# A change to a kernel

A Trainium2 kernel in Tile for eight cores. Each change is traced through the code before it is run; then its result is given, and at the end why.

## The inputs

From the reference program:

~~~python
kernel_name = 'mk_flamingo_gated_d1_seqx_r2_0164e8'
~~~

The reference program's inputs, by name, type and shape, before any split over the cores:

~~~text
x: bfloat16 [4, 2048, 512]
ctx_768: bfloat16 [4, 77, 384]
g_xattn: bfloat16 [1]
g_ffn: bfloat16 [1]
L0_xattn_Wq: bfloat16 [512, 1024]
L0_xattn_Wk: bfloat16 [384, 1024]
L0_xattn_Wv: bfloat16 [384, 1024]
L0_xattn_Wo: bfloat16 [1024, 512]
L0_xattn_bo: bfloat16 [512]
L0_ffn_W: bfloat16 [8, 512, 512]
L0_ffn_b: bfloat16 [8, 512]
L0_ffn_logits: bfloat16 [8]
L0_ffn_u: bfloat16 [8]
~~~

## The kernel

This version passes the check below.

~~~python
import math
from concourse import bass, mybir
from concourse.libnrt import ArmIdentity
from concourse.masks import make_identity
from concourse.kernels.custom_comms.operand import get_peer_info
ACT = mybir.ActivationFunctionType
ALU = mybir.AluOpType
AX = mybir.AxisListType
ENG = mybir.EngineType
BF = mybir.dt.bfloat16
F32 = mybir.dt.float32
U32 = mybir.dt.uint32
H, DH, J = 16, 64, 77
D, CD, ID = 512, 384, 1024
NT = 8
PW = 2 * J
UW = 8 * J
VS = 128 + PW
EPS = 1e-5
SCALE = 0.125
N_ARMS = 128
XG = (2, 2, 4)
HB = 2 * PW
SHARED = (3, 4, 5, 6, 7)
def input_shard_spec():
    return {
        "x": (("core_a", "core_b"), "hbm", None),
        "ctx_768": (("core_a", "core_b"), None, None),
        "L0_xattn_Wq": (None, "hbm"),
        "L0_xattn_Wk": (None, "hbm"),
        "L0_xattn_Wv": (None, "hbm"),
        "L0_xattn_Wo": ("hbm", None),
    }
def _root_table():
    arms = [ArmIdentity(k, n=N_ARMS) for k in range(N_ARMS)]
    return {(a.node_id_4, a.logical): a.pa for a in arms}
def kernel(tc, ins, outs):
    nc = tc.nc
    ins = {k: (v[:] if len(v.shape) == 1 else v[tuple([slice(None)] * len(v.shape))]) for k, v in ins.items()}
    x, ctx = ins["x"], ins["ctx_768"]
    out = outs[0][:, :, :].flatten_outer_dims()
    xin = x.flatten_outer_dims().rearrange("(t p) d -> p t d", p=128)
    roots = _root_table()
    with (
        tc.sbuf_pool(name="const", bufs=1) as cp,
        tc.sbuf_pool(name="stat", bufs=6) as sp,
        tc.sbuf_pool(name="work", bufs=3) as wp,
        tc.psum_pool(name="psS", bufs=2) as psS,
        tc.psum_pool(name="psT", bufs=2) as psT,
        tc.psum_pool(name="psM", bufs=2) as psM,
        tc.collective(replica_groups=[list(range(8))],
                      shared_outs=[(recv := cp.tile([128, 7, NT, D], BF, name="recv"))[:],
                                   (aoth := cp.tile([128, 4, UW + 2], BF, name="aoth"))[:],
                                   (both := cp.tile([128, 5, D], BF, name="both"))[:]], sems=NT + 11) as cc,
        tc.manual_schedule(engines={ENG.PE, ENG.Activation, ENG.DVE, ENG.Pool}),
    ):
        ys = cp.tile([128, NT, D], BF, name="ys")
        x_t = [cp.tile([128, n, D], BF, name=f"xg{i}") for i, n in enumerate(XG)]
        x_sb = [x_t[i][:, j, :] for i, n in enumerate(XG) for j in range(n)]
        ctx_sb = cp.tile([J, CD], BF, name="ctx")
        wk = cp.tile([128, 3, 512], BF, name="wk")
        wq = [cp.tile([128, 4, 256], BF, name=f"wq{i}") for i in range(2)]
        wv = cp.tile([128, 3, 512], BF, name="wv")
        wo = cp.tile([128, 4, D], BF, name="wo")
        wf = cp.tile([128, 4, D], BF, name="wf")
        wfc = cp.tile([128, 4, D], BF, name="wfc")
        bf_bc = cp.tile([128, D], BF, name="bf_bc")
        bo_sb = cp.tile([1, D], BF, name="bo_sb")
        g_sb = cp.tile([128, 2], BF, name="g_sb")
        lu = cp.tile([1, 2, 8], BF, name="lu")
        def xload(i):
            t0 = sum(XG[:i])
            (nc.scalar if i == 2 else nc.sync).dma_start(x_t[i][:], xin[:, t0:t0 + XG[i], :])
        nc.scalar.dma_start(ctx_sb[:], ctx[0])
        nc.scalar.preload_act_table_set("natural_log_exp_and_others")
        nc.scalar.dma_start(lu[:, 0, :], ins["L0_ffn_logits"].unsqueeze(0))
        nc.scalar.dma_start(lu[:, 1, :], ins["L0_ffn_u"].unsqueeze(0))
        for c0, c1 in ((0, 2), (2, 3)):
            nc.sync.dma_start(wk[:, c0:c1, :], ins["L0_xattn_Wk"].rearrange("(c p) n -> p c n", p=128)[:, c0:c1, :])
        for i in range(2):
            nc.sync.dma_start(wq[i][:], ins["L0_xattn_Wq"].rearrange("(c p) n -> p c n", p=128)
                              [:, :, i * 256:(i + 1) * 256])
        nc.sync.dma_start(g_sb[:, 0:1], ins["g_xattn"].partition_broadcast(128))
        nc.sync.dma_start(g_sb[:, 1:2], ins["g_ffn"].partition_broadcast(128))
        xload(0)
        nc.sync.dma_start(wv[:], ins["L0_xattn_Wv"].rearrange("(c p) n -> p c n", p=128))
        nc.sync.dma_start(bo_sb[:], ins["L0_xattn_bo"].unsqueeze(0))
        nc.sync.dma_start(wo[:], ins["L0_xattn_Wo"].rearrange("(c p) n -> p c n", p=128))
        xload(1)
        ident = cp.tile([128, 128], BF, name="ident")
        make_identity(nc, ident[:])
        kbd = cp.tile([128, 4, PW], BF, name="kbd")
        vz = cp.tile([128, 4 * VS], BF, name="vz")
        bown = cp.tile([128, 5, D], BF, name="bown")
        aown = cp.tile([128, 4, UW + 2], BF, name="aown")
        nc.gpsimd.memset(aown[:, :, UW:UW + 2], 1.0)
        ab, bb = [aown, aoth], [bown, both]
        wqT = cp.tile([128, 4, D], BF, name="wqT")
        xTs = [cp.tile([128, 4, 128], BF, name=f"xT{t}") for t in range(NT)]
        ctxT = cp.tile([128, 3, J], BF, name="ctxT")
        warm = cp.tile([128, 512], BF, name="warm")
        nc.vector.memset(warm[:].bitcast(U32), 0)
        epsb = cp.tile([128, 1], F32, name="epsb")
        nc.vector.memset(epsb[:], EPS)
        lnsc = cp.tile([128, 1], F32, name="lnsc")
        nc.vector.memset(lnsc[:], math.log(SCALE))
        nmean = cp.tile([128, 128], BF, name="nmean")
        nc.vector.memset(nmean[:], -1.0 / D)
        nc.vector.memset(kbd[:].bitcast(U32), 0)
        nc.vector.memset(vz[:].bitcast(U32), 0)
        NP = 4
        pbuf = []
        for i in range(NP):
            pb = cp.tile([128, 5 * 128], BF, name=f"pb{i}")
            nc.vector.memset(pb[:, UW:], 0.0)
            if i % 2 == 0:
                nc.vector.memset(pb[:, UW:UW + 1], 1.0)
            pbuf.append(pb)
        bsel = cp.tile([1, 128], BF, name="bsel")
        nc.vector.memset(bsel[:], 0.0)
        th = cp.tile([128, 2], F32, name="th")
        def gates(step):
            if step == 0:
                nc.scalar.activation(th[:], g_sb[:], ACT.Exp, scale=2.0)
                nc.gpsimd.tensor_scalar(th[:], th[:], 1.0, None, ALU.add)
            else:
                nc.vector.reciprocal(th[:], th[:])
                nc.gpsimd.tensor_scalar(th[:], th[:], -2.0, 1.0, ALU.mult, ALU.add)
                r = UW - 4 * 128
                nc.gpsimd.tensor_copy(bsel[:, r:r + 1], th[0:1, 0:1])
        sel = cp.tile([1, 64], F32, name="sel")
        lmax, lsum, gum, z, mx = sel[:, 0:1], sel[:, 1:2], sel[:, 8:16], sel[:, 16:24], sel[:, 24:32]
        ex = sel[:, 32:40]
        idx = cp.tile([1, 8], U32, name="idx")
        def expert(step):
            if step == 0:
                nc.vector.tensor_reduce(lmax, lu[:, 0, :], AX.X, ALU.max)
                nc.gpsimd.tensor_tensor(z, lu[:, 0, :], lmax.to_broadcast([1, 8]), ALU.subtract)
            elif step == 1:
                nc.scalar.activation(gum, lu[:, 1, :], ACT.Ln)
                nc.scalar.activation(ex, z, ACT.Exp)
                nc.scalar.activation(gum, gum, ACT.Ln, scale=-1.0)
            elif step == 2:
                nc.vector.tensor_reduce(lsum, ex, AX.X, ALU.add)
            elif step == 3:
                nc.scalar.activation(lsum, lsum, ACT.Ln)
                nc.gpsimd.tensor_tensor(z, z, lsum.to_broadcast([1, 8]), ALU.subtract)
                nc.gpsimd.tensor_tensor(z, z, gum, ALU.subtract)
            else:
                nc.vector.max(mx, z)
                nc.vector.max_index(idx[:], mx, z)
                e = nc.sync.value_load(idx[0:1, 0:1], min_val=0, max_val=7)
                nc.sync.dma_start(
                    wf[:], ins["L0_ffn_W"][bass.ds(e, 1), :, :].rearrange("o (c p) n -> p (o c) n", p=128))
                nc.sync.dma_start(
                    bf_bc[:], ins["L0_ffn_b"][bass.ds(e, 1), :].rearrange("o d -> (o d)").partition_broadcast(128))
        def warm_up(n):
            ps = psM.tile([128, 512], F32, tag="M", name="warm_ps")
            for _ in range(n):
                nc.tensor.matmul(ps[:], warm[:, 0:128], warm[:], start=True, stop=True)
        def stats(src, ag):
            st = sp.tile([128, 6], F32, tag="bst", name="bst")
            nc.vector.bn_stats(st[:], src)
            nc.vector.bn_aggr(ag, st[:])
        sx = cp.tile([128, NT], F32, name="sx")
        sxx = cp.tile([128, NT], F32, name="sxx")
        rs1 = cp.tile([128, NT], F32, name="rs1")
        junk = cp.tile([128, D], BF, name="junk")
        def ln1_sq(t):
            nc.scalar.activation(junk[:], x_sb[t], ACT.Square, accum_out=sxx[:, t:t + 1])
        def ln1_mean(t):
            s1 = sx[:, t:t + 1]
            nc.scalar.activation(s1, s_ps[t, 0][:, 1, HB:HB + 1], ACT.Square, scale=1.0 / D)
            nc.gpsimd.tensor_scalar(s1, s1, -1.0, EPS, ALU.mult, ALU.add)
        def ln1_rstd(t):
            rs = rs1[:, t:t + 1]
            nc.scalar.activation(rs, sxx[:, t:t + 1], ACT.Ln, bias=sx[:, t:t + 1], scale=1.0 / D)
            nc.scalar.activation(rs, rs, ACT.Exp, bias=lnsc[:], scale=-0.5)
        xT_ps = {}
        def xT(t):
            xT_ps[t] = psT.tile([128, 5, 128], BF, tag="T", name="xT_ps")
            for k in range(4):
                nc.tensor.transpose(xT_ps[t][:, k, :], x_sb[t][:, k * 128:(k + 1) * 128], ident[:])
        def xT_copy(t, eng=nc.scalar.copy):
            eng(xTs[t][:], xT_ps[t][:, 0:4, :])
        wm = cp.tile([128, 4], F32, name="wm")
        wm_ps = psS.tile([128, 2, 512], F32, tag="S", name="wm_ps")
        def wq_mean(j):
            for i in (2 * j, 2 * j + 1):
                for k in range(4):
                    nc.tensor.matmul(wm_ps[:, j, i:i + 1], wq[j][:, k, (i % 2) * 128:(i % 2 + 1) * 128],
                                     nmean[:, 0:1], start=k == 0, stop=k == 3)
            nc.vector.tensor_copy(wm[:, 2 * j:2 * j + 2], wm_ps[:, j, 2 * j:2 * j + 2])
        def wq_t(i):
            dst = wqT[:, i, :].rearrange("p (k r) -> p k r", k=4)
            for k0, k1 in ((0, 2), (2, 4)) if i == 3 else ((0, 4),):
                act = i % 2 and k0 == 0
                pool, tag = (psT, "T") if act else (psM, "M")
                ps = pool.tile([128, 5, 128], BF, tag=tag, name="wT_ps")
                for k in range(k0, k1):
                    nc.tensor.transpose(ps[:, k, :], wq[i // 2][:, k, (i % 2) * 128:(i % 2 + 1) * 128], ident[:])
                if act:
                    lo = nc.scalar.activation(dst[:, k0:k1], ps[:, k0:k1], ACT.Identity, bias=wm[:, i:i + 1])
                else:
                    hi = nc.vector.tensor_scalar(dst[:, k0:k1], ps[:, k0:k1], wm[:, i:i + 1], None, ALU.add)
            if i == 3:
                tc.declare_no_dep(hi.ins, lo.ins, reason="they use different columns")
        def afold(c):
            if c == 2:
                ps = [psM.tile([128, 512], F32, tag="M", name="a_ps") for _ in range(2)]
            else:
                a2 = psS.tile([128, 2, 512], F32, tag="S", name="a_ps")
                ps = [a2[:, 0, :], a2[:, 1, :]]
            for i in range(4):
                nc.tensor.matmul(ps[i // 2][:, (i % 2) * PW:(i % 2 + 1) * PW],
                                 wqT[:, i, c * 128:(c + 1) * 128], kbd[:, i, :], start=True, stop=True)
            lo = nc.scalar.copy(aown[:, c, 0:HB], ps[0][:, 0:HB])
            hi = nc.vector.tensor_copy(aown[:, c, HB:UW], ps[1][:, 0:HB])
            tc.declare_no_dep(hi.ins, lo.ins, reason="they use different banks and columns")
        def ctx_t():
            ct = psT.tile([128, 5, 128], BF, tag="T", name="cT_ps")
            for k in range(3):
                nc.tensor.transpose(ct[:, k, :J], ctx_sb[:, k * 128:(k + 1) * 128], ident[:J, :J])
            nc.vector.tensor_copy(ctxT[:], ct[:, 0:3, :J])
        def proj(w):
            ps = psT.tile([128, 320], F32, tag="T", name="kv_ps")
            for i in range(4):
                for k in range(3):
                    nc.tensor.matmul(ps[:, i * J:(i + 1) * J], w[:, k, i * 128:(i + 1) * 128],
                                     ctxT[:, k, :], start=k == 0, stop=k == 2)
            return ps[:, 0:4 * J].rearrange("p (i j) -> p i j", i=4)
        def kproj():
            src = proj(wk)
            lo = nc.scalar.copy(kbd[0:64, :, 0:J], src[0:64])
            hi = nc.vector.tensor_copy(kbd[64:128, :, J:PW], src[64:128])
            tc.declare_no_dep(hi.ins, lo.ins, reason="they use different partitions")
        def vz_copy(src):
            dst = vz[:].rearrange("p (i w) -> p i w", w=VS)
            lo = nc.scalar.mul(dst[0:64, :, 0:J], src[0:64], th[0:64, 0:1])
            hi = nc.vector.tensor_scalar(dst[64:128, :, J:PW], src[64:128], th[64:128, 0:1], None, ALU.mult)
            tc.declare_no_dep(hi.ins, lo.ins, reason="they use different partitions")
        def bfold(c):
            pool, tag = (psT, "T") if c % 2 else (psM, "M")
            ps = pool.tile([128, 512], F32, tag=tag, name="b_ps")
            prs = [i for i in (c - 1, c) if 0 <= i < 4]
            for n, i in enumerate(prs):
                w0 = i * 256 + (c - i) * 128
                nc.tensor.matmul(ps[:], vz[:, w0:w0 + 128], wo[:, i, :],
                                 start=n == 0, stop=n == len(prs) - 1 and c < 4)
            if c == 4:
                nc.tensor.matmul(ps[:], bsel[:], bo_sb[:], start=False, stop=True)
            if c in (0, 1, 3):
                nc.vector.tensor_copy(bown[:, c, :], ps[:])
            else:
                nc.scalar.copy(bown[:, c, :], ps[:])
        def swap(dst, src, sem):
            for arm in tc.SwitchCoreId([ENG.Pool], n=N_ARMS):
                pi = get_peer_info(arm.pa, roots[(arm.node_id_4, arm.logical ^ 1)])
                cc.remote_dma(dst[:], src[:], remote_sem=sem, pid=pi.peer_pid,
                              routing_id=pi.peer_routing_id, dma_engine_mask=pi.peer_dma_mask)
                back = get_peer_info(roots[(arm.node_id_4, arm.logical ^ 1)], arm.pa)
                cc.wait_inc(sem, bin(back.peer_dma_mask).count("1"), acquire=[dst[:]])
        s_ps, pes, sms, pbs, pts, o_ps, x2s, x2Ts, x2ps = {}, {}, {}, {}, {}, {}, {}, {}, {}
        def s_mm(t, u, ks=range(4)):
            if 0 in ks:
                s_ps[t, u] = psS.tile([128, 2, 512], F32, tag="S", name="s_ps")
            ps = s_ps[t, u]
            for k in ks:
                for b in range(2):
                    n = HB + 1 if (u, b) == (0, 1) else HB
                    nc.tensor.matmul(ps[:, b, 0:n], xTs[t][:, k, :], ab[u][:, k, b * HB:b * HB + n],
                                     start=k == 0, stop=False, skip_group_check=True)
        nms, p_ps = {}, {}
        def s_max(t, u):
            nm = nms[t, u] = sp.tile([128, 8], BF, tag="nm", name="nm")
            sv = s_ps[t, u][:, :, 0:2 * PW]
            nc.vector.tensor_reduce(nm[:], sv.rearrange("p b (h j) -> p b h j", j=J), AX.X, ALU.max,
                                    negate=True)
        def s_sub(t, u):
            for b in range(2):
                nc.tensor.matmul(s_ps[t, u][:, b, 0:2 * PW], ident[:],
                                 nms[t, u][:, 4 * b:4 * b + 4].unsqueeze(2).to_broadcast([128, 4, J]),
                                 start=False, stop=True, skip_group_check=True)
        diffs = {}
        def s_sub_dve(t, u):
            df = diffs[t, u] = wp.tile([128, UW], F32, tag="df", name="df")
            nc.vector.tensor_tensor(df[:].rearrange("p (b h j) -> p b h j", b=2, j=J),
                                    s_ps[t, u][:, :, 0:2 * PW].rearrange("p b (h j) -> p b h j", j=J),
                                    nms[t, u][:].rearrange("p (b h) -> p b h", b=2).unsqueeze(3)
                                    .to_broadcast([128, 2, 4, J]), ALU.add)
        def s_exp(t, u):
            pe = pes[t, u] = wp.tile([128, UW], BF, tag="pe", name="pe")
            if (t, u) in diffs:
                nc.scalar.activation(pe[:], diffs[t, u][:], ACT.Exp, scale=rs1[:, t:t + 1])
                return
            nc.scalar.activation(pe[:].rearrange("p (b n) -> p b n", b=2), s_ps[t, u][:, :, 0:2 * PW],
                                 ACT.Exp, scale=rs1[:, t:t + 1])
        def s_sum(t, u):
            sm = sms[t, u] = sp.tile([128, 8], F32, tag="sm", name="sm")
            nc.vector.tensor_reduce(sm[:], pes[t, u][:].rearrange("p (h j) -> p h j", j=J), AX.X, ALU.add)
        def s_rec(t, u):
            nc.vector.reciprocal(sms[t, u][:], sms[t, u][:])
        def s_norm(t, u):
            pb = pbs[t, u] = pbuf[2 * (t % 2) + u]
            eng = nc.vector if (t, u) in ((0, 1), (NT - 1, 1)) else nc.gpsimd
            n = 5 if (t, u) in ((0, 0), (NT - 1, 1)) or u == 0 and t in SHARED else 8
            lo = eng.tensor_tensor(pb[:, 0:n * J].rearrange("p (h j) -> p h j", j=J),
                                   pes[t, u][:, 0:n * J].rearrange("p (h j) -> p h j", j=J),
                                   sms[t, u][:, 0:n].unsqueeze(2).to_broadcast([128, n, J]), ALU.mult)
            if (t, u) in ((0, 0), (NT - 1, 1)):
                hi = (nc.vector if t == 0 else nc.gpsimd).tensor_tensor(pb[:, n * J:UW].rearrange("p (h j) -> p h j", j=J),
                                             pes[t, u][:, n * J:].rearrange("p (h j) -> p h j", j=J),
                                             sms[t, u][:, n:].unsqueeze(2).to_broadcast([128, 8 - n, J]), ALU.mult)
                tc.declare_no_dep(hi.ins, lo.ins, reason="they use different columns")
                return
            for h in range(n, 8):
                hi = nc.scalar.mul(pb[:, h * J:(h + 1) * J], pes[t, u][:, h * J:(h + 1) * J], sms[t, u][:, h:h + 1])
                tc.declare_no_dep(hi.ins, lo.ins, reason="they use different columns")
        def p_t(t, u):
            pt = psT.tile([128, 5, 128], BF, tag="T", name="pT_ps")
            for c in range(5):
                nc.tensor.transpose(pt[:, c, :], pbs[t, u][:, c * 128:(c + 1) * 128], ident[:])
            p_ps[t, u] = pt
        def p_copy(t, u, eng=nc.scalar.copy):
            pts[t, u] = wp.tile([128, 5, 128], BF, tag="pts", name="pts")
            eng(pts[t, u][:], p_ps[t, u][:])
        def out_last(u, b, cs):
            for c in cs:
                nc.tensor.matmul(o_ps[NT - 1][b][:, 0, 0:256], pts[NT - 1, u][:, c, :],
                                 bb[u][:, c, b * 256:b * 256 + 256], start=False, stop=u == 1 and c == 4,
                                 skip_group_check=True)
        def out_mm(t, u, cs=range(5)):
            if u == 0:
                o_ps[t] = psM.tile([128, 512], F32, tag="M", name="o_ps")
            for c in cs:
                nc.tensor.matmul(o_ps[t][:], pts[t, u][:, c, :], bb[u][:, c, :], start=u == 0 and c == 0,
                                 stop=u == 1 and c == 4)
        r2s, x1bs, f_ps = {}, {}, {}
        def resid(t):
            x2s[t] = wp.tile([128, D], BF, tag="x2", name="x1")
            nc.vector.tensor_tensor(x2s[t][:], o_ps[t][:], x_sb[t], ALU.add)
        ag2 = {}
        def ln2_stats(t):
            ag2[t] = sp.tile([128, 2], F32, tag="bag", name="bag")
            stats(x2s[t][:], ag2[t][:])
        def ln2_rstd(t):
            r = r2s[t] = sp.tile([128, 1], F32, tag="rs", name="rs")
            nc.scalar.activation(r[:], ag2[t][:, 1:2], ACT.Ln, bias=epsb[:])
            nc.scalar.activation(r[:], r[:], ACT.Exp, scale=-0.5)
        def add_bias(t):
            x1bs[t] = wp.tile([128, D], F32, tag="x1b", name="x1b")
            nc.gpsimd.tensor_tensor(x1bs[t][:], x2s[t][:], bf_bc[:], ALU.add)
        def x2_t(t):
            x2ps[t] = psT.tile([128, 5, 128], BF, tag="T", name="x2T_ps")
            for k in range(4):
                nc.tensor.transpose(x2ps[t][:, k, :], x2s[t][:, k * 128:(k + 1) * 128], ident[:])
        def x2_copy(t):
            x2Ts[t] = wp.tile([128, 4, 128], BF, tag="x2T", name="x2T")
            if t == 0:
                nc.vector.tensor_scalar(x2Ts[t][:], x2ps[t][:, 0:4, :], th[:, 1:2], None, ALU.mult)
            elif t < NT - 2:
                nc.scalar.mul(x2Ts[t][:], x2ps[t][:, 0:4, :], th[:, 1:2])
            else:
                nc.scalar.copy(x2Ts[t][:], x2ps[t][:, 0:4, :])
        def ffn_mm(t, ks=range(4)):
            if ks[0] == 0:
                f_ps[t] = psM.tile([128, 512], F32, tag="M", name="f_ps")
            for k in ks:
                nc.tensor.matmul(f_ps[t][:], x2Ts[t][:, k, :], (wfc if t < NT - 2 else wfs)[:, k, :], start=k == 0, stop=k == 3)
        def ffn_add(t):
            nc.vector.scalar_tensor_tensor(ys[:, t, :], f_ps[t][:], r2s[t][:, 0:1], x1bs[t][:], ALU.mult, ALU.add)
        rows = out[1024:, :].rearrange("(s t p) d -> p s t d", s=7, t=NT)
        def send(t):
            pairs = ((1, 2), (4, 6), (2, 4), (6, 8))
            parts = {NT - 3: pairs, NT - 2: pairs, NT - 1: pairs}
            first = {NT - 3: NT - 1, NT - 2: NT + 3, NT - 1: NT + 7}.get(t, t)
            groups = [(lo, hi, cc.sems[first + k]) for k, (lo, hi) in enumerate(parts.get(t, ((1, 8),)))]
            halves = (slice(0, 256), slice(256, 512)) if t == NT - 1 else (slice(0, 512),)
            for arm in tc.SwitchCoreId([ENG.Pool, ENG.SP], n=N_ARMS):
                r = arm.logical % 8
                root = roots[(arm.node_id_4, arm.logical - r)]
                if r:
                    pi = get_peer_info(arm.pa, root)
                    (sem,) = [g[2] for g in groups if g[0] <= r < g[1]]
                    for cols in halves:
                        cc.remote_dma(recv[:, r - 1, t, cols], ys[:, t, cols], remote_sem=sem,
                                      pid=pi.peer_pid, routing_id=pi.peer_routing_id,
                                      dma_engine_mask=pi.peer_dma_mask)
                else:
                    if t == 0:
                        cc.wait_entry_barrier(synchronizes=[recv[:]])
                    nc.sync.dma_start(out[t * 128:(t + 1) * 128, :], ys[:, t, :])
                    for lo, hi, sem in groups:
                        inc = 0
                        for s in range(lo, hi):
                            src = roots[(arm.node_id_4, arm.logical + s)]
                            inc += bin(get_peer_info(src, arm.pa).peer_dma_mask).count("1") * len(halves)
                        cc.wait_inc(sem, inc, acquire=[recv[:, lo - 1:hi - 1, t, :]])
                    for lo, hi, sem in groups:
                        nc.sync.dma_start(rows[:, lo - 1:hi - 1, t, :], recv[:, lo - 1:hi - 1, t, :])
        warm_up(6)
        ctx_t()
        warm_up(1)
        kproj()
        wq_mean(0)
        wq_t(0)
        wq_t(1)
        wq_mean(1)
        wq_t(2)
        wq_t(3)
        xT(0)
        xT_copy(0, nc.vector.tensor_copy)
        gates(0)
        for c in range(3):
            afold(c)
        gates(1)
        kv = proj(wv)
        afold(3)
        vz_copy(kv)
        swap(aoth, aown, cc.sems[NT - 3])
        s_mm(0, 0)
        ln1_mean(0)
        ln1_sq(0)
        ln1_rstd(0)
        xT(1)
        s_max(0, 0)
        xT_copy(1)
        expert(0)
        bfold(0)
        bfold(1)
        bfold(2)
        s_sub(0, 0)
        s_exp(0, 0)
        expert(1)
        s_sum(0, 0)
        s_rec(0, 0)
        s_norm(0, 0)
        expert(2)
        expert(3)
        bfold(3)
        bfold(4)
        swap(both, bown, cc.sems[NT - 2])
        s_mm(0, 1)
        xT(2)
        s_max(0, 1)
        s_sub_dve(0, 1)
        expert(4)
        xT_copy(2, nc.vector.tensor_copy)
        p_t(0, 0)
        p_copy(0, 0)
        s_mm(1, 0)
        s_exp(0, 1)
        s_max(1, 0)
        ln1_sq(1)
        ln1_mean(1)
        xload(2)
        wmean = cp.tile([128, D], BF, name="wmean")
        def wf_mean():
            ps = psM.tile([128, 512], F32, tag="M", name="wf_ps")
            for k in range(4):
                nc.tensor.matmul(ps[:], nmean[:], wf[:, k, :], start=k == 0, stop=k == 3)
            return ps
        def wf_mean_copy(ps):
            nc.vector.tensor_copy(wmean[:], ps[:])
        wfs = cp.tile([128, 4, D], BF, name="wfs")
        def wf_scale(k):
            nc.gpsimd.tensor_scalar(wfs[:, k, :], wfc[:, k, :], th[:, 1:2], None, ALU.mult)
        def wf_center(eng, ks):
            for k in ks:
                eng.tensor_tensor(wfc[:, k, :], wf[:, k, :], wmean[:], ALU.add)
        def do(f, t, *a):
            if 0 <= t < NT:
                f(t, *a)
        def last_resid(t, b):
            cols = slice(b * 256, b * 256 + 256)
            ps = psS.tile([128, 2, 512], F32, tag="S", name="o7_ps")
            o_ps.setdefault(t, []).append(ps)
            nc.tensor.matmul(ps[:, 0, 0:256], ident[:], x_sb[t][:, cols], start=True, stop=False,
                             skip_group_check=True)
        sq2 = cp.tile([128, 2], F32, name="sq2")
        def ln2_sums(t):
            nc.scalar.activation(junk[:], x2s[t][:], ACT.Copy, accum_out=sq2[:, 0:1])
            nc.scalar.activation(sq2[:, 0:1], sq2[:, 0:1], ACT.Square, scale=1.0 / D)
            nc.gpsimd.tensor_scalar(sq2[:, 0:1], sq2[:, 0:1], -1.0, EPS, ALU.mult, ALU.add)
            nc.scalar.activation(junk[:], x2s[t][:], ACT.Square, accum_out=sq2[:, 1:2])
            r = r2s[t] = sp.tile([128, 1], F32, tag="rs", name="rs")
            nc.scalar.activation(r[:], sq2[:, 1:2], ACT.Ln, bias=sq2[:, 0:1], scale=1.0 / D)
            nc.scalar.activation(r[:], r[:], ACT.Exp, scale=-0.5)
        def tail(t):
            x1 = x2s[t] = wp.tile([128, D], BF, tag="x2", name="x1")
            x1b = x1bs[t] = wp.tile([128, D], F32, tag="x1b", name="x1b")
            xt = x2Ts[t] = wp.tile([128, 4, 128], BF, tag="x2T", name="x2T")
            st = cp.tile([128, 2, 6], F32, name="bst7")
            ag2[t] = sp.tile([128, 2], F32, tag="bag", name="bag")
            half = [slice(0, 256), slice(256, 512)]
            out_last(1, 0, range(5))
            nc.scalar.copy(x1[:, half[0]], o_ps[t][0][:, 0, 0:256])
            out_last(1, 1, range(5))
            nc.vector.bn_stats(st[:, 0, :], x1[:, half[0]])
            nc.gpsimd.tensor_tensor(x1b[:, half[0]], x1[:, half[0]], bf_bc[:, half[0]], ALU.add)
            nc.scalar.copy(x1[:, half[1]], o_ps[t][1][:, 0, 0:256])
            fs = [psM.tile([128, 512], F32, tag="M", name="f_ps") for _ in range(2)]
            for b in range(2):
                ps = psT.tile([128, 5, 128], BF, tag="T", name="x2T_ps")
                for k in (2 * b, 2 * b + 1):
                    nc.tensor.transpose(ps[:, k, :], x1[:, k * 128:(k + 1) * 128], ident[:])
                if b:
                    nc.scalar.copy(xt[:, 2:4, :], ps[:, 2:4, :])
                else:
                    nc.vector.tensor_copy(xt[:, 0:2, :], ps[:, 0:2, :])
            nc.vector.bn_stats(st[:, 1, :], x1[:, half[1]])
            nc.vector.bn_aggr(ag2[t][:], st[:])
            nc.gpsimd.tensor_tensor(x1b[:, half[1]], x1[:, half[1]], bf_bc[:, half[1]], ALU.add)
            ln2_rstd(t)
            for ks in ((0, 1), (2, 3)):
                for b in range(2):
                    for k in ks:
                        nc.tensor.matmul(fs[b][:, 0:256], xt[:, k, :], wfs[:, k, half[b]],
                                         start=k == 0, stop=k == 3, skip_group_check=True)
            for b in range(2):
                nc.vector.scalar_tensor_tensor(ys[:, t, half[b]], fs[b][:, 0:256], r2s[t][:, 0:1],
                                               x1b[:, half[b]], ALU.mult, ALU.add)
            send(t)
        s_sum(0, 1)
        s_rec(0, 1)
        s_norm(0, 1)
        out_mm(0, 0)
        ln1_rstd(1)
        s_sub(1, 0)
        s_exp(1, 0)
        xT(3)
        s_mm(1, 1)
        s_sum(1, 0)
        s_rec(1, 0)
        s_norm(1, 0)
        p_t(0, 1)
        p_copy(0, 1)
        s_mm(2, 0)
        s_max(1, 1)
        s_sub_dve(1, 1)
        s_exp(1, 1)
        wps = wf_mean()
        p_t(1, 0)
        wf_mean_copy(wps)
        p_copy(1, 0, nc.vector.tensor_copy)
        ln1_mean(2)
        wf_center(nc.gpsimd, (2, 3))
        s_max(2, 0)
        s_sum(1, 1)
        out_mm(0, 1)
        resid(0)
        s_rec(1, 1)
        s_norm(1, 1)
        xT_copy(3)
        ln1_sq(2)
        ln1_rstd(2)
        nc.scalar.mul(bf_bc[:], bf_bc[:], th[:, 1:2])
        s_sub_dve(2, 0)
        out_mm(1, 0)
        s_mm(2, 1, range(2))
        x2_t(0)
        x2_copy(0)
        s_exp(2, 0)
        s_mm(2, 1, range(2, 4))
        xT(4)
        wf_center(nc.vector, (0, 1))
        s_sum(2, 0)
        s_rec(2, 0)
        s_norm(2, 0)
        add_bias(0)
        ln2_stats(0)
        p_t(1, 1)
        p_copy(1, 1)
        ffn_mm(0)
        xT_copy(4)
        ln1_sq(3)
        ln2_rstd(0)
        s_max(2, 1)
        s_sub_dve(2, 1)
        out_mm(1, 1)
        p_t(2, 0)
        p_copy(2, 0)
        resid(1)
        ffn_add(0)
        send(0)
        s_exp(2, 1)
        for t in range(2, NT - 1):
            s_mm(t + 1, 0, range(1 if t == 3 else 0, 4))
            ln1_mean(t + 1)
            if t > 6:
                resid(t - 1)
            s_sum(t, 1)
            s_rec(t, 1)
            s_norm(t, 1)
            add_bias(t - 1)
            s_max(t + 1, 0)
            s_sub_dve(t + 1, 0)
            if t == 3:
                ffn_add(1)
                send(1)
            ln2_stats(t - 1)
            out_mm(t, 0)
            ln1_rstd(t + 1)
            x2_t(t - 1)
            x2_copy(t - 1)
            s_exp(t + 1, 0)
            do(xT, t + 3)
            s_mm(t + 1, 1)
            s_sum(t + 1, 0)
            s_rec(t + 1, 0)
            p_t(t, 1)
            p_copy(t, 1)
            do(xT_copy, t + 3)
            last = t == NT - 2
            if last:
                ln2_rstd(t - 1)
            s_norm(t + 1, 0)
            if not last:
                ln2_rstd(t - 1)
            if t < 6:
                wf_scale(t - 2)
            ffn_mm(t - 1)
            s_max(t + 1, 1)
            if last:
                out_mm(t, 1)
                s_sub(t + 1, 1)
            else:
                s_sub_dve(t + 1, 1)
            if t > 5:
                ffn_add(t - 1)
                send(t - 1)
            if not last:
                out_mm(t, 1)
            if t == 2:
                s_mm(4, 0, range(1))
            if t < 6:
                resid(t)
            if not 3 <= t <= 5:
                s_exp(t + 1, 1)
            p_t(t + 1, 0)
            if last:
                resid(t)
            p_copy(t + 1, 0, nc.vector.tensor_copy if t == 2 or last else nc.scalar.copy)
            if 3 <= t <= 5:
                ffn_add(t - 1)
                send(t - 1)
                s_exp(t + 1, 1)
            do(ln1_sq, t + 2)
        t = NT - 1
        add_bias(t - 1)
        last_resid(t, 0)
        x2_t(t - 1)
        x2_copy(t - 1)
        last_resid(t, 1)
        for c in range(3):
            for b in range(2):
                out_last(0, b, (c,))
        s_sum(t, 1)
        s_rec(t, 1)
        s_norm(t, 1)
        ln2_sums(t - 1)
        ffn_mm(t - 1, range(3))
        p_t(t, 1)
        p_copy(t, 1, nc.vector.tensor_copy)
        ffn_mm(t - 1, range(3, 4))
        for c in range(3, 5):
            for b in range(2):
                out_last(0, b, (c,))
        ffn_add(t - 1)
        send(t - 1)
        tail(t)
~~~

## The check

Each version is built for the chip and then run in the instruction-level simulator with its race detector on. The run must end, and the outputs must be finite and agree with the reference within bounds. A version can fail by a data race, a semaphore race, a deadlock, NaN or inf, wrong values, a read of memory that it has not written, or a refusal by the build. The simulator fills memory that was never written with NaN and refuses most reads of bytes that still belong to an earlier tile. Tile gives a tile its slot at its first write; tiles of one tag take their slots in the order in which the code first writes them, while other ready work may be reordered; a deadlock over slots is found when the kernel is built.

## Change 1, to the kernel above

~~~diff
--- before.py
+++ after.py
@@ -168,13 +168,16 @@
         junk = cp.tile([128, D], BF, name="junk")
         def ln1_sq(t):
             nc.scalar.activation(junk[:], x_sb[t], ACT.Square, accum_out=sxx[:, t:t + 1])
-        def ln1_mean(t):
+        def ln1_mean(t, after=None):
             s1 = sx[:, t:t + 1]
             nc.scalar.activation(s1, s_ps[t, 0][:, 1, HB:HB + 1], ACT.Square, scale=1.0 / D)
-            nc.gpsimd.tensor_scalar(s1, s1, -1.0, EPS, ALU.mult, ALU.add)
+            if after:
+                after(t)
+            nc.gpsimd.tensor_scalar(s1, sxx[:, t:t + 1], 1.0 / D, s1, ALU.mult, ALU.subtract)
+            nc.gpsimd.tensor_scalar(s1, s1, 0.0, EPS, ALU.max, ALU.add)
         def ln1_rstd(t):
             rs = rs1[:, t:t + 1]
-            nc.scalar.activation(rs, sxx[:, t:t + 1], ACT.Ln, bias=sx[:, t:t + 1], scale=1.0 / D)
+            nc.scalar.activation(rs, sx[:, t:t + 1], ACT.Ln)
             nc.scalar.activation(rs, rs, ACT.Exp, bias=lnsc[:], scale=-0.5)
         xT_ps = {}
         def xT(t):
@@ -419,8 +422,7 @@
         vz_copy(kv)
         swap(aoth, aown, cc.sems[NT - 3])
         s_mm(0, 0)
-        ln1_mean(0)
-        ln1_sq(0)
+        ln1_mean(0, ln1_sq)
         ln1_rstd(0)
         xT(1)
         s_max(0, 0)
@@ -428,10 +430,10 @@
         expert(0)
         bfold(0)
         bfold(1)
-        bfold(2)
         s_sub(0, 0)
         s_exp(0, 0)
         expert(1)
+        bfold(2)
         s_sum(0, 0)
         s_rec(0, 0)
         s_norm(0, 0)
@@ -445,14 +447,13 @@
         s_max(0, 1)
         s_sub_dve(0, 1)
         expert(4)
-        xT_copy(2, nc.vector.tensor_copy)
         p_t(0, 0)
         p_copy(0, 0)
         s_mm(1, 0)
         s_exp(0, 1)
         s_max(1, 0)
-        ln1_sq(1)
-        ln1_mean(1)
+        xT_copy(2, nc.vector.tensor_copy)
+        ln1_mean(1, ln1_sq)
         xload(2)
         wmean = cp.tile([128, D], BF, name="wmean")
         def wf_mean():
@@ -481,10 +482,11 @@
         def ln2_sums(t):
             nc.scalar.activation(junk[:], x2s[t][:], ACT.Copy, accum_out=sq2[:, 0:1])
             nc.scalar.activation(sq2[:, 0:1], sq2[:, 0:1], ACT.Square, scale=1.0 / D)
-            nc.gpsimd.tensor_scalar(sq2[:, 0:1], sq2[:, 0:1], -1.0, EPS, ALU.mult, ALU.add)
             nc.scalar.activation(junk[:], x2s[t][:], ACT.Square, accum_out=sq2[:, 1:2])
+            nc.gpsimd.tensor_scalar(sq2[:, 0:1], sq2[:, 1:2], 1.0 / D, sq2[:, 0:1], ALU.mult, ALU.subtract)
+            nc.gpsimd.tensor_scalar(sq2[:, 0:1], sq2[:, 0:1], 0.0, EPS, ALU.max, ALU.add)
             r = r2s[t] = sp.tile([128, 1], F32, tag="rs", name="rs")
-            nc.scalar.activation(r[:], sq2[:, 1:2], ACT.Ln, bias=sq2[:, 0:1], scale=1.0 / D)
+            nc.scalar.activation(r[:], sq2[:, 0:1], ACT.Ln)
             nc.scalar.activation(r[:], r[:], ACT.Exp, scale=-0.5)
         def tail(t):
             x1 = x2s[t] = wp.tile([128, D], BF, tag="x2", name="x1")
@@ -543,7 +545,6 @@
         p_t(1, 0)
         wf_mean_copy(wps)
         p_copy(1, 0, nc.vector.tensor_copy)
-        ln1_mean(2)
         wf_center(nc.gpsimd, (2, 3))
         s_max(2, 0)
         s_sum(1, 1)
@@ -553,6 +554,7 @@
         s_norm(1, 1)
         xT_copy(3)
         ln1_sq(2)
+        ln1_mean(2)
         ln1_rstd(2)
         nc.scalar.mul(bf_bc[:], bf_bc[:], th[:, 1:2])
         s_sub_dve(2, 0)
~~~

### Trace

1. Hunks in order.
 - `ln1_mean` gains `after`. Its Pool part becomes two `tensor_scalar` calls on `s1 = sx[:, t:t+1]`, the first also reading `sxx[:, t:t+1]`.
 - `ln1_rstd` takes Ln of `sx` alone, with no bias or scale.
 - The t=0 calls become `ln1_mean(0, ln1_sq)`.
 - `bfold(2)` (tag M in psM, Activation copy) moves behind `s_sub(0,0)`, `s_exp(0,0)` and `expert(1)`.
 - `xT_copy(2)` (DVE, releases a T tile) moves behind `s_max(1,0)`. The t=1 calls become `ln1_mean(1, ln1_sq)`.
 - `ln2_sums` gets the same rearrangement on `sq2`.
 - `ln1_mean(2)` moves from before `wf_center(nc.gpsimd, (2, 3))` to after `ln1_sq(2)`.
 - No new tile, tag or semaphore appears.

2. Arithmetic of LN1. Is the same variance formed? Activation writes s1 = (sum/512)^2, since column HB of bank 1 is the product with the ones column `aown[:, :, UW:UW + 2]`. Pool then forms sxx·(1/512) − s1, clamps at 0 and adds 1e-5. The old form was Ln(sxx/512 + (1e-5 − mean²)). The Ln argument agrees apart from rounding and the clamp, and it is now at least about 1e-5, so Ln cannot see a negative. The Exp with `bias=lnsc[:], scale=-0.5` is untouched. The values hold.

3. Operand legality. `nc.gpsimd.tensor_scalar(s1, sxx[:, t:t + 1], 1.0 / D, s1, ALU.mult, ALU.subtract)` has SBUF operands only, all F32 [128,1], with one immediate and one pointer scalar. The Trainium skill (PSUM page) bars GpSimd from PSUM; the PSUM read stays in the Activation Square, so that bar is not met. `wf_scale` already gives Pool a pointer scalar from `th`. Output and scalar name the same single element per partition, so there is one read and one write of it, with no later element left to read an overwritten scalar. The second call depends on the first through the same `s1` range, on the same partitions, and the GPSIMD page says a core serves the same 16 partitions in every instruction. `mult` followed by `subtract` gives (in·a) − b, the order step 2 needs.

4. Is `sxx[:, t]` written before every new Pool read?
 - t=0 and t=1: `after(t)` runs `ln1_sq` inside `ln1_mean`, before the Pool line.
 - t=2: `ln1_sq(2)` now stands directly before `ln1_mean(2)`.
 - t=3: the loop at t=2 calls `ln1_mean(3)`; `ln1_sq(3)` was called before the loop, ahead of `ln2_rstd(0)`.
 - t=4: `do(ln1_sq, t + 2)` at the end of loop trip 2 writes column 4; trip 3 reads it.
 - t=7: trip 5 writes column 7 and trip 6 reads it; trip 6's `do(ln1_sq, 8)` is skipped.

 Each read follows its write in program order under this column, so Tile records a true dependency and orders Activation against Pool. `x_sb[0]` and `x_sb[1]` come from `xload(0)`, with no new timing need.

5. Does the new Activation-to-Pool edge close a cycle? At t=0, Activation runs Square, `ln1_sq(0)`, then Ln. Ln waits for Pool's two operations, which wait for the first swap and `ln1_sq(0)`. The first swap needs the aown blocks on both cores, all issued earlier. At t=1, Square waits for `s_mm(1,0)`, which needs `xTs[1]` and the slot of `s_ps[0,0]`, last read by `s_exp(0,0)`, earlier. Every edge points to an earlier line.

6. `bfold(2)`. Could the delayed bown[:, 2, :] hang the second swap? Activation order is now `s_exp(0,0)`, the three `expert(1)` activations, then the bfold(2) copy. `s_exp(0,0)` needs `ln1_rstd(0)`, hence the first swap, but nothing from the second. `swap(both, bown, ...)` still comes after `bfold(4)`, so chunk 2 is written before it is sent. M tiles keep the order bfold 0, 2, 4: bfold(2) and bfold(4) can take slots freed by the afold(2) copies and the bfold(0) copy, all earlier. PE runs `s_sub(0,0)` first, waiting on `s_max(0,0)`, which waits on `s_mm(0,0)` and on the Square of `ln1_mean(0)`, both earlier. No cycle.

7. `xT_copy(2)`. Does the later release starve tag T, which has two slots? Tiles run bfold(1), bfold(3), xT(2), p_t(0,0), xT(3), p_t(0,1). xT(2) and p_t(0,0) take the two slots, both released by copies that precede them. Between p_t(0,0) and the moved copy no T tile is first written: `s_mm(1,0)` uses tag S. xT(3) comes well after the moved copy. The DVE now waits for `s_max(1,0)`, hence `s_mm(1,0)` on PE, before copying; PE reaches `s_mm(1,0)` without xTs[2], since it needs xTs[1] alone. The first read of xTs[2] is `s_mm(2,0)`, later. This closes.

8. `ln1_mean(2)` moved later. Does `s_ps[2,0]` still hold its data? The Square reads bank 1 of that S tile. The lines passed over are `wf_center`, `s_max(2,0)` (a read), `s_sum(1,1)`, `out_mm(0,1)`, `resid(0)`, `s_rec`, `s_norm(1,1)`, `xT_copy(3)` and `ln1_sq(2)`; none writes it. `s_mm(2,1)` follows and takes the slot of `s_ps[1,1]`, already freed by `s_sub_dve(1,1)`. The reuse by `s_mm(3,0)` comes after the Square and after `s_sub_dve(2,0)`. Both Activation and DVE read this bank; the PSUM page counts read against read as a collision, and Tile's bank tracking serialises two engines on one bank of a tensor.

9. Does Activation stall for ever at `ln1_rstd(2)`? Its Pool operations now queue behind `wf_center` and `s_norm(1,1)`. The former needs `wf_mean_copy`. The latter needs `s_rec(1,1)`, behind `resid(0)` on DVE, which needs `out_mm(0,1)`, `p_copy(0,1)` and the second swap. `s_sum(1,1)` needs `s_exp(1,1)`. All are issued before the waiting Ln, and Activation's own parts stand earlier in its queue. The stall is finite.

10. `ln2_sums`. `sq2[:, 0:1]` gets the sum, then its scaled square; `sq2[:, 1:2]` gets the Square sum before Pool reads it. Pool writes column 0 twice, then Ln reads column 0. The second `junk` write follows the first on Activation. The result is again var + 1e-5. Column 1 is read after its accumulator write under a tracked dependency.

11. Weighing. No fault came out of any hunk. The riskiest new access is the Pool read of `sxx` in the loop, closed by `do(ln1_sq, t + 2)` in the trip before; next is the late read of `s_ps[2,0]`, closed by `s_mm(3,0)` coming afterwards. The forecast is that the version passes; the remaining doubt lies in builder rules for the mixed immediate and pointer scalars.

Verdict before the run: it passes the check (chance of passing: 90 in 100).

### Result

The version passed the check.

## Why change 1 passed

A near version read memory that it had not written, or went out of bounds:

~~~text
concourse.bass_interp.WorkerFailure: Worker process crashed during simulation: 1 (exit code 1), 2 (exit code 1), 3 (exit code 1), 4 (exit code 1), 5 (exit code 1), 6 (exit code 1), 7 (exit code 1), 8 (exit code 1)
Worker 1 raised RuntimeError: Attempt to read data for sbuf tensor sxx_197 (id: 53) accessed memory that's uninitialized
(The other workers' errors are in this exception's `raised`, and on stderr.)
~~~

From that version to this one:

~~~diff
--- before.py
+++ after.py
@@ -546,5 +546,4 @@
         wf_mean_copy(wps)
         p_copy(1, 0, nc.vector.tensor_copy)
-        ln1_mean(2)
         wf_center(nc.gpsimd, (2, 3))
         s_max(2, 0)
@@ -556,4 +555,5 @@
         xT_copy(3)
         ln1_sq(2)
+        ln1_mean(2)
         ln1_rstd(2)
         nc.scalar.mul(bf_bc[:], bf_bc[:], th[:, 1:2])
~~~

Change 1 makes `ln1_mean` read a second buffer. Its Pool line now takes `sxx[:, t:t + 1]`, which only `ln1_sq(t)` writes, through `accum_out`. Before the change that column was read only in `ln1_rstd`.

The easiest place to break was t=2. The call `ln1_mean(2)` used to stand before `wf_center(nc.gpsimd, (2, 3))`, well ahead of `ln1_sq(2)`. The passing version has `ln1_sq(2)`, `ln1_mean(2)`, `ln1_rstd(2)` in that order, so the write of column 2 precedes the Pool read in program order and Tile orders the two engines.

The near version differs only in that placement. There the read comes first, and the message names `sxx_197` as "uninitialized". The message does not print the column; it is column 2, since the place of `ln1_mean(2)` against `ln1_sq(2)` is all that differs from the version that passed. The deciding rule is the check's: a version can fail by a read of memory that it has not written.

The other trips hold. At t=0 and t=1 `after(t)` runs `ln1_sq` before the Pool line. Column 3 is written before the loop. For columns 4 to 7, `do(ln1_sq, t + 2)` writes one trip before `ln1_mean(t + 1)` reads.

The later Square at t=2 still finds its sum: `s_mm(2, 1)` takes the slot of `s_ps[1, 1]`, and `s_mm(3, 0)` reuses the slot of `s_ps[2, 0]` only afterwards.

The trace in hindsight. The forecast was right. Step 4 decided it, with "t=2: `ln1_sq(2)` now stands directly before `ln1_mean(2)`", and step 8 checked the price of that move in PSUM.

Steps 5 and 6 overstate one wait: "which wait for the first swap" and "hence the first swap". `s_mm(0, 0)` reads `ab[0]`, which is `aown`, this core's own buffer, and `cc.wait_inc` holds no engine by default. Pool's operations stand only behind the issue of the send; the data arriving in `aoth` is first read in `s_mm(0, 1)`. The conclusion of no cycle is unaffected.

The pass settles step 11's doubt about mixed immediate and pointer scalars for the builder and simulator; a chip run is not run.

To carry over. When a helper gains a read of a buffer that another helper fills, check at every call, the unrolled ones before the loop included, that the filling call for the same column stands earlier in program order.
